# A change to a kernel

A Trainium2 kernel in Tile. Each change is traced through the code before it is run; then its result is given, and at the end why.

## The inputs

The reference program's inputs, by name, type and shape:

~~~text
x: float32 [8, 256, 128]
ctx_768: float32 [8, 512, 96]
L0_xattn_wq1: float32 [128, 1024]
L0_xattn_wk1: float32 [128, 1024]
L0_xattn_wv1: float32 [128, 1024]
L0_xattn_wo1: float32 [1024, 128]
L0_xattn_bo1: float32 [128]
L0_xattn_wq2: float32 [128, 1024]
L0_xattn_wk2: float32 [96, 1024]
L0_xattn_wv2: float32 [96, 1024]
L0_xattn_wo2: float32 [1024, 128]
L0_xattn_bo2: float32 [128]
L0_xattn_w_ff1: float32 [128, 1024]
L0_xattn_b_ff1: float32 [1024]
L0_xattn_w_ff2: float32 [512, 128]
L0_xattn_b_ff2: float32 [128]
L0_xattn_ln1_g: float32 [128]
L0_xattn_ln1_b: float32 [128]
L0_xattn_ln2_g: float32 [128]
L0_xattn_ln2_b: float32 [128]
L0_xattn_ln3_g: float32 [128]
L0_xattn_ln3_b: float32 [128]
L1_xattn_W_text: float32 [128, 128]
L1_xattn_b_text: float32 [128]
L1_xattn_W_audio: float32 [96, 128]
L1_xattn_b_audio: float32 [128]
L1_xattn_W_out: float32 [128, 128]
L1_xattn_b_out: float32 [128]
L1_xattn_g1: float32 [128]
L1_xattn_beta1: float32 [128]
L1_xattn_g2: float32 [128]
L1_xattn_beta2: float32 [128]
L1_xattn_g_out: float32 [128]
L1_xattn_beta_out: float32 [128]
L2_xattn_ln1_g: float32 [128]
L2_xattn_ln1_b: float32 [128]
L2_xattn_ln2_g: float32 [128]
L2_xattn_ln2_b: float32 [128]
L2_xattn_ln3_g: float32 [128]
L2_xattn_ln3_b: float32 [128]
L2_xattn_sa_wq: float32 [128, 128]
L2_xattn_sa_bq: float32 [128]
L2_xattn_sa_wk: float32 [128, 128]
L2_xattn_sa_bk: float32 [128]
L2_xattn_sa_wv: float32 [128, 128]
L2_xattn_sa_bv: float32 [128]
L2_xattn_sa_wo: float32 [128, 128]
L2_xattn_sa_bo: float32 [128]
L2_xattn_ca_wq: float32 [128, 128]
L2_xattn_ca_bq: float32 [128]
L2_xattn_ca_wk: float32 [128, 96]
L2_xattn_ca_bk: float32 [128]
L2_xattn_ca_wv: float32 [128, 96]
L2_xattn_ca_bv: float32 [128]
L2_xattn_ca_wo: float32 [128, 128]
L2_xattn_ca_bo: float32 [128]
L2_xattn_mlp_w1: float32 [512, 128]
L2_xattn_mlp_b1: float32 [512]
L2_xattn_mlp_w2: float32 [128, 512]
L2_xattn_mlp_b2: float32 [128]
L3_xattn_norm_w: float32 [128]
L3_xattn_wq: float32 [128, 128]
L3_xattn_wkv: float32 [96, 256]
L3_xattn_wout: float32 [128, 128]
~~~

## The kernel

This version passes the check below. Parts that the changes do not touch are left out, as marked.

~~~python
import math
from contextlib import ExitStack
import concourse.bass as bass
import concourse.tile as tile
from concourse import mybir
from concourse.masks import make_identity
from concourse._compat import with_exitstack
F32 = mybir.dt.float32
F32R = mybir.dt.float32r
I32 = mybir.dt.int32
AF = mybir.ActivationFunctionType
ALU = mybir.AluOpType
AX = mybir.AxisListType
P = 128
B = 8
S = 256
T2 = 512
D = 128
DC = 96
NH = 16
HD0 = 64
HD = 8
HP = 32
NG = 4
NB = B * S // P
QB = S // P
# ... lines 27 to 47 left out
def tile_kernel(ctx: ExitStack, tc: tile.TileContext, a: dict, out: bass.AP):
    nc = tc.nc
    PSUM = bass.MemoryType.PSUM
    const = ctx.enter_context(tc.tile_pool(name="const", bufs=1))
    small = ctx.enter_context(tc.tile_pool(name="small", bufs=4))
    mid = ctx.enter_context(tc.tile_pool(name="mid", bufs=2))
    def load(name, shape, src=None, pool=const):
        t = pool.tile(shape, F32, tag=name, name=name)
        nc.sync.dma_start(t, a[name] if src is None else src)
        return t
    x = const.tile([P, NB, D], F32, tag="x", name="x")
# ... lines 59 to 61 left out
    ident = const.tile([P, P], F32, tag="ident", name="ident")
    make_identity(nc, ident)
    identr = const.tile([P, P], F32R, tag="identr", name="identr")
    nc.vector.tensor_copy(identr, ident)
# ... lines 66 to 69 left out
    def col(name, i=0):
        return cols[:, COL0[name] + i : COL0[name] + i + 1]
    def inv_sqrt(dst, v, mul, add):
        n = v.shape[-1]
        t = small.tile([P, 16], F32, tag="ve", name="ve")
        nc.gpsimd.tensor_scalar(t[:, :n], v, mul, add, ALU.mult, ALU.add)
        nc.gpsimd.tensor_tensor(dst, t[:, :n], mhalf[:, :n], ALU.pow)
    def normed(srcs, eps=1e-5):
        n = len(srcs)
        mv = small.tile([P, 4, 2], F32, tag="mv", name="mv")
        for i, s in enumerate(srcs):
            st = small.tile([P, 6], F32, tag="st", name="st")
            nc.vector.bn_stats(st, s)
            nc.vector.bn_aggr(mv[:, i, :], st)
        rstd = small.tile([P, 4], F32, tag="rstd", name="rstd")
        inv_sqrt(rstd[:, :n], mv[:, :n, 1], 1.0, eps)
        xn = mid.tile([P, 4, D], F32, tag="xn", name="xn")
        for i, s in enumerate(srcs):
            nc.vector.tensor_scalar(
                xn[:, i, :], s, mv[:, i, 0:1], rstd[:, i : i + 1], ALU.subtract, ALU.mult
            )
        return xn
    def f32(t):
        return t.bitcast(F32)
    def mm3(dst, w, s, start=True, stop=True):
        (wh, wl), (sh, sl) = w, s
        nc.tensor.matmul(dst, wh, sh, start=start, stop=False)
        nc.tensor.matmul(dst, wh, sl, start=False, stop=False)
        nc.tensor.matmul(dst, wl, sh, start=False, stop=stop)
    l0 = ExitStack()
    w0 = l0.enter_context(tc.tile_pool(name="w0", bufs=1))
    at0 = l0.enter_context(tc.tile_pool(name="at0", bufs=2))
    dram0 = l0.enter_context(tc.tile_pool(name="dram0", bufs=2, space=bass.MemoryType.DRAM))
    pp0 = ctx.enter_context(tc.tile_pool(name="pp0", bufs=2, space=PSUM))
    ps0 = ctx.enter_context(tc.tile_pool(name="ps0", bufs=2, space=PSUM))
    pc0 = ctx.enter_context(tc.tile_pool(name="pc0", bufs=3, space=PSUM))
    po0 = ctx.enter_context(tc.tile_pool(name="po0", bufs=1, space=PSUM))
    def pr_tile(dt=F32):
        return pp0.tile([P, 512], dt, tag="pr", name="pr")
    QC = 4 * HD0
    weights0 = {}
    def load_weights0(cross, g):
        n = "2" if cross else "1"
        for s in "qkv":
            K = DC if cross and s != "q" else D
            st = w0.tile([P, QC], F32, tag="wst", name="wst", bufs=4)
# ... lines 116 to 121 left out
    def cut(pair, *index):
        return tuple(t[index] for t in pair)
# ... lines 124 to 137 left out
    khd = w0.tile([P, 2, 2, 2 * T2], F32R, tag="khd", name="khd")
    kl2 = w0.tile([P, 2, 2, 2 * T2], F32R, tag="kl2", name="kl2")
# ... lines 140 to 145 left out
    for i in range(2):
        t = w0.tile([P, QB, P], F32R, tag=f"nm_{i}", name=f"nm_{i}")
        nc.gpsimd.memset(f32(t), 0.0)
        nms.append(t)
    wos = {}
    def load_wo(cross):
        n = "2" if cross else "1"
        t = w0.tile([P, 8, D], F32, tag="wo", name="wo")
# ... lines 154 to 159 stand in the diff
            self.NT = self.T // P
            self.bo = "L0_xattn_bo2" if cross else "L0_xattn_bo1"
        def begin(self):
            b = self.b
            ln = "L0_xattn_ln2" if self.cross else "L0_xattn_ln1"
            xn = normed([x[:, b * QB + i, :] for i in range(QB)])
            tr = pr_tile()
            for i in range(QB):
                nc.tensor.transpose(tr[:, i * P : (i + 1) * P], xn[:, i, :], ident)
            hf = at0.tile([P, S], F32, tag="hf", name="hf", bufs=1)
            nc.vector.tensor_scalar(
                hf, tr[:, :S], col(ln + "_g"), col(ln + "_b"), ALU.mult, ALU.add
            )
            hh = at0.tile([P, S], F32R, tag="hh", name="hh")
            hl = at0.tile([P, S], F32R, tag="hl", name="hl")
            nc.scalar.copy(hh, hf)
            nc.gpsimd.tensor_tensor(hl, hf, f32(hh), ALU.subtract)
            self.h = self.src = (hh, hl)
            if self.cross:
                cf = at0.tile([DC, T2], F32, tag="cf", name="cf", bufs=1)
                nc.sync.dma_start(cf, a["ctxT"][:, b * T2 : (b + 1) * T2])
                ch = at0.tile([DC, T2], F32R, tag="ch", name="ch")
# ... lines 182 to 187 stand in the diff
                xb, xb, bias(self.bo).unsqueeze(1).to_broadcast([P, QB, D]), ALU.add
            )
            self.acc = at0.tile([P, S], F32, tag="acc", name="acc")
            self.oT = []
# ... lines 192 to 202 left out
        def divide(self, g):
            bc = at0.tile([P, 2, S], F32, tag="bc", name="bc", bufs=4)
            rows = self.rows.rearrange("(c j g) s -> g j c s", c=2, j=2)
            for j in range(2):
                nc.sync.dma_start(
                    bc[j * HD0 : (j + 1) * HD0], rows[g, j].unsqueeze(0).to_broadcast([HD0, 2, S])
                )
            nc.gpsimd.tensor_tensor(self.oT[g], self.oT[g], bc, ALU.mult)
        def output(self, q):
            o = pr_tile()
            for c in range(8):
                nc.tensor.matmul(
                    o[:, :D], self.oT[c // 2][:, c % 2, q * P : (q + 1) * P], wos[self.cross][:, c, :],
                    start=(c == 0), stop=(c == 7),
                )
            xb = x[:, self.b * QB + q, :]
            nc.vector.tensor_tensor(xb, o[:, :D], xb, ALU.add)
    HALVES = ((slice(0, HD0), slice(HD0, P)), (slice(HD0, P), slice(0, HD0)))
    parity = [0]
    class Quad:
        def __init__(self, job, g):
            self.job, self.g = job, g
        def before(self):
            return [self.job.begin] if self.g == 0 else []
        def project(self):
            return [self.queries] + [lambda c=c: self.keys(c) for c in range(1 if self.job.T == S else 2)]
        def queries(self):
# ... lines 230 to 236 left out
            pq = pr_tile().rearrange("p (c s) -> p c s", c=2)
# ... lines 238 to 247 left out
        def keys(self, i):
            job, T = self.job, self.job.T
            w = weights0[job.cross, "k", self.g]
            pairs = range(2) if T == S else [i]
            pk = pr_tile().rearrange("p (c t) -> p c t", t=T)
            for n, c in enumerate(pairs):
                mm3(pk[:, n], cut(w, slice(None), slice(c * P, (c + 1) * P)), job.src)
            cs = slice(pairs[0], pairs[-1] + 1)
            for j, (own, other) in enumerate(HALVES):
                kh = self.khd[own, cs, j]
                nc.scalar.copy(kh, pk[own])
                nc.vector.tensor_tensor(self.kl2[own, cs, j], pk[own], f32(kh), ALU.subtract)
                nc.sync.dma_start(f32(self.khd[other, cs, j]), f32(kh))
        def values(self, t0):
# ... lines 262 to 268 left out
        def maxima(self, c, j):
            T = self.job.T
            own = HALVES[j][0]
            at = 64 * (1 - j) + 32 * c
            per = 512 // T
            for q0 in range(0, QB, per):
                sc = ps0.tile([P, 512], F32, tag="s1", name="s1").rearrange("p (q t) -> p q t", t=T)
                for n in range(per):
                    q = q0 + n
                    nc.tensor.matmul(
                        sc[:, n], self.m1[own, c, j, q * P : (q + 1) * P], self.khd[own, c, j],
                        start=True, stop=True,
                    )
                nc.vector.tensor_reduce(
                    self.nm[:, q0 : q0 + per, at], sc, AX.X, ALU.max, negate=True
                )
        def shift(self):
            tr = pr_tile(F32R)
            for q in range(QB):
                nc.tensor.transpose(tr[:, q * P : (q + 1) * P], self.nm[:, q, :], identr)
            for j, (own, other) in enumerate(HALVES):
                nc.scalar.copy(
                    self.m2[other, :, j], f32(tr[other, :S]).unsqueeze(1).to_broadcast([HD0, 2, S])
                )
        def scores(self):
            return [lambda c=c, j=j: self.maxima(c, j) for c in range(2) for j in range(2)] + [self.shift]
        def weigh(self, c, j):
# ... lines 296 to 298 left out
            NT = self.job.NT
            pts = []
            for t0 in range(0, NT, 2):
                sc = pc0.tile([P, 2, S], F32, tag="sc", name="sc")
                for n in range(2):
                    ks = slice((t0 + n) * P, (t0 + n + 1) * P)
# ... lines 305 to 321 left out
        def attend(self, c):
            if c == 0:
                self.o = po0.tile([P, 2, S], F32, tag="o", name="o")
            NT = self.job.NT
# ... lines 326 to 358 left out
        length = 1.0
        def stages(self):
            job, g = self.job, self.g
            ahead = 1 if job.cross else 3
            parts = [
# ... lines 364 to 371 left out
            if g == 3:
                parts += [
                    (1.5, 2.0, [job.denominators] + [lambda i=i: job.divide(i) for i in range(4)]),
                    (3.0, 4.0, [lambda q=q: job.output(q) for q in range(QB)]),
                ]
            if job.b == B - 1 and not job.cross:
                parts.append((-2.0, -2.0, [lambda: load_weights0(True, g)]))
                if g == 3:
                    parts.append((4.0, 4.0, [lambda: load_wo(True)]))
            return parts
    def run(items):
        at, start = [], 0.0
        for i, item in enumerate(items):
            for n, (lo, hi, steps) in enumerate(item.stages()):
                for k, s in enumerate(steps):
                    at.append((start + lo + (hi - lo) * (k + 0.5) / len(steps), n, i, k, s))
            start += item.length
        for *_, s in sorted(at, key=lambda e: e[:4]):
# ... lines 390 to 408 stand in the diff
    qds = []
# ... lines 410 to 423 stand in the diff
    wout1 = load("L1_xattn_W_out", [D, D], pool=w1)
    wkv3 = halves("L3_xattn_wkv", DC, 0, 2 * D)
    heads = {}
    def load_heads(s, g):
        k = DC if s == "ca" else D
        n = "L2_xattn_" + s
        heads[s, g] = tuple(halves(n + w, K, g * P, P, f"{w}{g}") for w, K in (("_wq", D), ("_wk", k)))
    for g in range(NG):
        load_heads("sa", g)
    for s, k in (("sa", D), ("ca", DC)):
        n = "L2_xattn_" + s
        heads[s] = load(n + "_wv", [k, D], pool=w1), chunks(n + "_wo", 2)
    wq3 = load("L3_xattn_wq", [D, D], pool=w1)
# ... lines 437 to 452 stand in the diff
            nc.vector.tensor_scalar(f, tr[:, : n * P], g, None, ALU.mult)
        else:
            nc.vector.tensor_scalar(f, tr[:, : n * P], g, b, ALU.mult, ALU.add)
        return f
    def context(b):
        cf = at1.tile([DC, T2], F32, tag="cf1", name="cf1", bufs=2)
        nc.sync.dma_start(cf, a["ctxT"][:, b * T2 : (b + 1) * T2])
        return cf
    def add_bias(b0, n, name):
        xb = x[:, b0 : b0 + n, :]
        nc.gpsimd.tensor_tensor(xb, xb, bias(name).unsqueeze(1).to_broadcast([P, n, D]), ALU.add)
# ... lines 464 to 478 stand in the diff
            if c0 == 0:
                self.uT = at1.tile([P, 4, S], F32, tag="b4", name="uT", bufs=4)
            def columns(i):
                return cut(forward[self.gated][0][i // 4], slice(None), slice(i % 4 * P, (i % 4 + 1) * P))
            def product(pool, tag, i0):
                o = pool.tile([P, 2, S], F32, tag=tag, name=tag)
                for e in range(2):
                    mm3(o[:, e], columns(i0 + e), self.h)
                return o
            gate = product(ps0, "s1", c0 + (4 if self.gated else 0))
            lin = product(pc0, "sc", c0) if self.gated else None
            for e in range(2):
                c = c0 + e
                if not self.gated:
                    nc.scalar.activation(
                        self.uT[:, c, :], gate[:, e], AF.Gelu, bias=col("L2_xattn_mlp_b1", c)
                    )
                    continue
                g = at1.tile([P, S], F32, tag="g", name="g")
                nc.scalar.activation(
                    g, gate[:, e], AF.Gelu_apprx_tanh, bias=col("L0_xattn_b_ff1", 4 + c)
                )
                nc.vector.scalar_tensor_tensor(
                    self.uT[:, c, :], lin[:, e], col("L0_xattn_b_ff1", c), g, ALU.add, ALU.mult
                )
        def down(self, i):
            o = pr_tile()
            for c in range(4):
                nc.tensor.matmul(
                    o[:, :D], self.uT[:, c, i * P : (i + 1) * P], forward[self.gated][1][:, c, :],
                    start=(c == 0), stop=(c == 3),
                )
# ... lines 511 to 529 stand in the diff
            self.tp = at1.tile([P, QB, D], F32, tag="tp", name="tp")
            nc.vector.tensor_tensor(
                self.tp, tp[:, :QB], bias("L1_xattn_b_text").unsqueeze(1).to_broadcast([P, QB, D]), ALU.add
            )
            v = pr_tile().rearrange("p (t d) -> p t d", d=D)
            for t in range(4):
                nc.tensor.matmul(v[:, t], cf[:, t * P : (t + 1) * P], waudio, start=True, stop=True)
            self.v = at1.tile([P, 4, D], F32, tag="v1", name="v1", bufs=3)
            nc.vector.tensor_tensor(
# ... lines 539 to 550 stand in the diff
                self.sums = small.tile([P, QB], F32, tag="sums1", name="sums1")
            sc = ps0.tile([P, T2], F32, tag="s1", name="sc1")
            mm3(sc, cut(self.q, slice(None), slice(q * P, (q + 1) * P)), self.k)
            nm = small.tile([P, 1], F32, tag="nm1", name="nm1")
            nc.vector.tensor_reduce(nm, sc, AX.X, ALU.max, negate=True)
            nms = small.tile([P, 1], F32, tag="nms1", name="nms1")
            nc.vector.tensor_scalar(nms, nm, SCALE1, None, ALU.mult)
            nc.scalar.activation(
                self.pr[:, q, :], sc, AF.Exp, bias=nms, scale=SCALE1,
                accum_out=self.sums[:, q : q + 1],
            )
        def turn(self, t):
            if t == 0:
                self.pT = at1.tile([P, 4, S], F32, tag="b4", name="p1T", bufs=4)
            tr = pc0.tile([P, 2, S], F32, tag="sc", name="tr1")
            for e in range(2):
                for q in range(QB):
                    nc.tensor.transpose(
                        tr[:, e, q * P : (q + 1) * P], self.pr[:, q, (t + e) * P : (t + e + 1) * P], ident
                    )
            nc.scalar.copy(self.pT[:, t : t + 2, :], tr)
        def attend(self):
# ... lines 573 to 575 left out
            self.oT = at1.tile([D, S], F32, tag="un", name="o1T", bufs=6)
            nc.scalar.copy(self.oT, o[:, 0])
# ... lines 578 to 580 left out
        def output(self):
            b = self.b
            o = pr_tile().rearrange("p (t d) -> p t d", d=D)
            y = at1.tile([P, QB, D], F32, tag="y", name="y1")
            for q in range(QB):
                nc.tensor.matmul(o[:, q], self.oT[:, q * P : (q + 1) * P], wout1, start=True, stop=True)
                nc.vector.scalar_tensor_tensor(
                    y[:, q, :], o[:, q], self.rs[:, q : q + 1], x[:, b * QB + q, :], ALU.mult, ALU.add
                )
            yn = normed([y[:, q, :] for q in range(QB)])
            xb = x[:, b * QB : (b + 1) * QB, :]
            gain, shift = (
                bias("L1_xattn_" + n).unsqueeze(1).to_broadcast([P, QB, D]) for n in ("g_out", "beta_out")
            )
            nc.gpsimd.tensor_tensor(yn[:, :QB], yn[:, :QB], gain, ALU.mult)
# ... lines 596 to 606 stand in the diff
        nc.gpsimd.memset(t, 0.0)
        t2 = t.rearrange("p t (g a i) d -> p (t g) a i d", a=2, i=4)
        for e in range(2):
            for n in range(2):
                c = 2 * HD + 2 * n + e
                nc.gpsimd.memset(t2[:, :, e, :, c : c + 1], 1.0)
    nm2s = [w1.tile([P, QB, P], F32R, tag=f"nm2_{i}", name=f"nm2_{i}") for i in range(3)]
    for t in nm2s:
        nc.gpsimd.memset(f32(t), 0.0)
    turns = [0, 0, 0]
    def rsqrt(y, v):
        t = small.tile([P, 2 * NH], F32, tag="nt", name="nt")
        nc.vector.tensor_scalar(t.bitcast(I32), v.bitcast(I32), 1, None, ALU.logical_shift_right)
        nc.vector.tensor_scalar(y.bitcast(I32), t.bitcast(I32), -1.0, float(0x5F3759DF), ALU.mult, ALU.add)
        for _ in range(3):
# ... lines 622 to 624 left out
    class Heads8:
        def set_values(self, v, t0, n, name=None):
            dst = self.vpad.rearrange("p t (g a i) d -> p t g a i d", a=2, i=4)[:, t0 : t0 + n]
            src = v.rearrange("p t (g a i d) -> p t g a i d", g=2, a=2, i=4)
            for e in range(2):
                to = dst[:, :, :, e, :, e * HD : (e + 1) * HD]
                if name is None:
                    nc.scalar.copy(to, src[:, :, :, e])
                else:
                    b = bias(name).rearrange("p (g a i d) -> p g a i d", g=2, a=2, i=4)[:, :, e]
                    nc.vector.tensor_tensor(
                        to, src[:, :, :, e], b.unsqueeze(1).to_broadcast([P, n, 2, 4, HD]), ALU.add
                    )
        def divide(self, G):
            un = self.un[G]
            d0 = dram1.tile([P, S], F32, tag="d0", name="d0")
            nc.sync.dma_start(d0, un)
# ... lines 642 to 650 left out
            bc = at1.tile([P, S], F32, tag="bc2", name="bc2", bufs=3)
            nc.sync.dma_start(bc, d1.unsqueeze(1).to_broadcast([16, HD, S]))
            nc.gpsimd.tensor_tensor(un, un, bc, ALU.mult)
        def output(self, q):
# ... lines 655 to 663 stand in the diff
                nc.sync.dma_start(out[blk * P : (blk + 1) * P, :], y)
            else:
                residual(blk, o)
    class Job2(Heads8):
        scale, last = HD**-0.5, False
        def __init__(self, b, cross):
            self.b, self.cross, self.T = b, cross, (T2 if cross else S)
            self.NT = self.T // P
# ... lines 672 to 687 stand in the diff
            turns[0] ^= 1
            self.vpad = vpads[turns[0]]
            v = pr_tile().rearrange("p (t d) -> p t d", d=D)
# ... lines 691 to 712 stand in the diff
        def maxima(self, item, i):
            T, per = self.T, 512 // self.T
            r = slice(HP * i, HP * (i + 1))
            if i == 0:
                turns[1] += 1
                item.nm = nm2s[turns[1] % 3]
            for q0 in range(0, QB, per):
                sc = ps0.tile([P, 512], F32, tag="s1", name="s2").rearrange("p (q t) -> p q t", t=T)
                for n in range(per):
                    q = q0 + n
                    nc.tensor.matmul(
                        sc[:, n], item.q[r, q * P : (q + 1) * P], item.k[r, :], start=True, stop=True
                    )
                nc.vector.tensor_reduce(
                    item.nm[:, q0 : q0 + per, HP * i], sc, AX.X, ALU.max, negate=True
                )
# ... lines 729 to 754 stand in the diff
                sq = mid.tile([P, D], F32, tag="sq", name="sq")
                nc.scalar.activation(sq, x[:, b * QB + q, :], AF.Square, accum_out=ss[:, q : q + 1])
            rstd = small.tile([P, QB], F32, tag="rstd3", name="rstd3")
            inv_sqrt(rstd, ss, 1.0 / D, 1e-5)
            xn = mid.tile([P, 4, D], F32, tag="xn", name="xn3")
            for q in range(QB):
# ... lines 761 to 785 stand in the diff
                return t, t.rearrange("p n (h d) -> p n h d", d=HD)
            def table(t, d0, d1):
                return t[:, t0 : t0 + 2, d0:d1].unsqueeze(2).to_broadcast([P, 2, NH, d1 - d0])
            rot, rot4 = work("rot")
# ... lines 790 to 799 left out
            ss = small.tile([P, 2 * NH], F32, tag="ss", name="ss")
            nc.vector.tensor_reduce(ss.rearrange("p (n h) -> p n h", h=NH), oth4, AX.X, ALU.add)
            nc.vector.tensor_scalar(ss, ss, 1e-24, None, ALU.max)
            rn = small.tile([P, 2 * NH], F32, tag="rn", name="rn")
            rsqrt(rn, ss)
            nc.vector.tensor_tensor(
                rot4, rot4,
# ... lines 807 to 855 stand in the diff
            for i in range(4):
                r = slice(HP * i, HP * (i + 1))
                nc.gpsimd.tensor_scalar(self.qd[r, i, :], f32(q[r]), 1.0, 0.0, ALU.mult, ALU.add)
        def weigh(self, t, i2):
            sc = pc0.tile([P, 2, S], F32, tag="sc", name="sc2")
            nc.tensor.matmul(
                sc, self.k[:, t * P : (t + 1) * P], self.qd[:, 2 * i2 : 2 * i2 + 2, :], start=True, stop=True
            )
            pT = at1.tile([P, 2, S], F32, tag="p2T", name="p2T", bufs=7)
            nc.scalar.activation(pT, sc, AF.Exp, scale=self.job.scale)
            self.pT[t, i2] = pT
        def attend(self, t):
# ... lines 868 to 870 left out
            for i in range(4):
                nc.tensor.matmul(
                    job.o[i * HP : (i + 1) * HP, 0], job.vpad[:, t, NG * g + i, :],
                    self.pT[t, i // 2][:, i % 2],
                    start=(g % 2 == 0 and t == 0), stop=(g % 2 == 1 and t == job.NT - 1),
                )
            if g % 2 == 1 and t == job.NT - 1:
                un = at1.tile([P, S], F32, tag="un", name="un", bufs=6)
                nc.scalar.copy(un, job.o[:, 0])
                job.un.append(un)
        def stages(self):
            job, g = self.job, self.g
            self.pT = {}
            steps = []
            for t in range(job.NT):
                steps += [lambda t=t, i2=i2: self.weigh(t, i2) for i2 in range(2)]
# ... lines 887 to 897 stand in the diff
    items += [Group(job, g) for job in [Job2(b, c) for c in (False, True) for b in range(B)] for g in range(4)]
    items += [Forward(b0, False) for b0 in range(0, NB, QB)]
    items += [Group(job, g) for job in [Job3(b) for b in range(B)] for g in range(4)]
    run(items)
def _arrays(inputs):
    import numpy as np
    f = {k: np.asarray(v) for k, v in inputs.items()}
    arrays = {
        "x": f["x"].reshape(B * S, D),
        "ctxT": f["ctx_768"].reshape(B * T2, DC).T,
# ... lines 908 to 912 left out
    def repeated(w, at=(1, 9, 17)):
        w = w.reshape(*w.shape[:-1], NH, HD)
# ... lines 915 to 968 left out
~~~

## The check

Each version is built for the chip and then run in the instruction-level simulator with its race detector on. The run must end, and the outputs must be finite and agree with the reference within bounds. A version can fail by a data race, a semaphore race, a deadlock, NaN or inf, wrong values, a read of memory that it has not written, or a refusal by the build. The simulator fills memory that was never written with NaN and refuses most reads of bytes that still belong to an earlier tile. Tile gives a tile its slot at its first write; tiles of one tag take their slots in the order in which the code first writes them, while other ready work may be reordered; a deadlock over slots is found when the kernel is built.

## Change 1, to the kernel above

~~~diff
--- before.py
+++ after.py
@@ -154,6 +154,8 @@
         nc.sync.dma_start(t, a[f"L0_xattn_wo{n}"].rearrange("(c p) e -> p c e", p=P))
         wos[cross] = t
     load_wo(False)
+    kept = ctx.enter_context(tc.tile_pool(name="kept", bufs=1, space=bass.MemoryType.DRAM))
+    halved_context = kept.tile([B, DC, 2, T2], F32, tag="halved", name="halved")
     class Job0:
         def __init__(self, b, cross):
             self.b, self.cross, self.T = b, cross, (T2 if cross else S)
@@ -182,6 +184,8 @@
                 cl = at0.tile([DC, T2], F32R, tag="cl", name="cl")
                 nc.scalar.copy(ch, cf)
                 nc.gpsimd.tensor_tensor(cl, cf, f32(ch), ALU.subtract)
+                for e, t in enumerate((ch, cl)):
+                    nc.sync.dma_start(halved_context[b, :, e], f32(t))
                 self.src = (ch, cl)
             xb = x[:, b * QB : (b + 1) * QB, :]
             nc.gpsimd.tensor_tensor(
@@ -390,19 +394,22 @@
             s()
     run([Quad(job, g) for job in [Job0(b, c) for c in (False, True) for b in range(B)] for g in range(4)])
     l0.close()
+    wf = ctx.enter_context(tc.tile_pool(name="wf", bufs=1, reuse_waits="tile"))
+    at1 = ctx.enter_context(tc.tile_pool(name="at1", bufs=2, reuse_waits="tile"))
     w1 = ctx.enter_context(tc.tile_pool(name="w1", bufs=1, reuse_waits="tile"))
-    at1 = ctx.enter_context(tc.tile_pool(name="at1", bufs=2, reuse_waits="tile"))
     dram1 = ctx.enter_context(tc.tile_pool(name="dram1", bufs=3, space=bass.MemoryType.DRAM))
-    def halves(name, K, c0=0, n=P, tag=None):
+    def pinned(ins):
+        return tc.keep_in_program_order(ins)
+    def halves(name, K, c0=0, n=P, tag=None, pool=w1):
         st = at1.tile([P, 512], F32, tag="wst1", name="wst1")
         nc.sync.dma_start(st[:K, :n], a[name][:, c0 : c0 + n])
-        hl = w1.tile([P, 2, n], F32R, tag=tag or name, name=name)[:K]
+        hl = pool.tile([P, 2, n], F32R, tag=tag or name, name=name)[:K]
         h, l = hl[:, 0], hl[:, 1]
         nc.scalar.copy(h, st[:K, :n])
         nc.gpsimd.tensor_tensor(l, st[:K, :n], f32(h), ALU.subtract)
         return h, l
-    def chunks(name, n, tag=None):
-        t = w1.tile([P, n, D], F32, tag=tag or name, name=name)
+    def chunks(name, n, tag=None, pool=w1):
+        t = pool.tile([P, n, D], F32, tag=tag or name, name=name)
         nc.sync.dma_start(t, a[name].rearrange("(c p) e -> p c e", p=P))
         return t
     forward = {}
@@ -410,14 +417,14 @@
     def load_forward(gated):
         n = "L0_xattn_w_ff" if gated else "L2_xattn_mlp_w"
         if gated:
-            up = [halves(n + "1", D, i * 512, 512, f"big{i}") for i in range(2)]
+            up = [halves(n + "1", D, i * 512, 512, f"big{i}", wf) for i in range(2)]
         else:
-            up = [halves(n + "1", D, 0, 512)]
+            up = [halves(n + "1", D, 0, 512, pool=wf)]
             for i in range(3):
-                t = w1.tile([P, 4, S], F32R, tag=f"big{i}", name=f"qd{i}")
+                t = wf.tile([P, 4, S], F32R, tag=f"big{i}", name=f"qd{i}")
                 nc.gpsimd.memset(f32(t), 0.0)
                 qds.append(t)
-        forward[gated] = (up, chunks(n + "2", 4, "down"))
+        forward[gated] = (up, chunks(n + "2", 4, "down", wf))
     load_forward(True)
     wtext = load("L1_xattn_W_text", [D, D], pool=w1)
     waudio = load("L1_xattn_W_audio", [DC, D], pool=w1)
@@ -437,16 +444,23 @@
     wout3 = chunks("L3_xattn_wout", 2)
     cos = load("cos", [P, 4, HD], pool=w1)
     sin = load("sin", [P, 4, HD], pool=w1)
+    def pair(K, n):
+        t = at1.tile([P, 2, n], F32R, tag=f"hl{n}", name=f"hl{n}", bufs=3 if n == S else 2)[:K]
+        return t[:, 0], t[:, 1], t
     def split(src, K, n):
-        h, l = (at1.tile([P, n], F32R, tag=f"{e}{n}", name=f"{e}{n}", bufs=3 if n == S else 2)[:K] for e in "hl")
+        h, l, _ = pair(K, n)
         nc.scalar.copy(h, src)
         nc.gpsimd.tensor_tensor(l, src, f32(h), ALU.subtract)
+        return h, l
+    def context_halves(b):
+        h, l, t = pair(DC, T2)
+        nc.sync.dma_start(f32(t), halved_context[b])
         return h, l
     def transposed(src, n, g, b):
         tr = pr_tile()
         for i in range(n):
-            nc.tensor.transpose(tr[:, i * P : (i + 1) * P], src[:, i, :], ident)
-        f = at1.tile([D, n * P], F32, tag=f"f{n}", name=f"f{n}", bufs=4 - n if n < 4 else 1)
+            pinned(nc.tensor.transpose(tr[:, i * P : (i + 1) * P], src[:, i, :], ident))
+        f = at1.tile([D, n * P], F32, tag=f"f{n}", name=f"f{n}", bufs=3 if n < 4 else 1)
         if g is None:
             nc.scalar.copy(f, tr[:, : n * P])
         elif b is None:
@@ -464,15 +478,16 @@
     def residual(blk, o, dst=None):
         nc.vector.tensor_tensor(x[:, blk, :] if dst is None else dst, o, x[:, blk, :], ALU.add)
     class Forward:
-        length = 1.0
         def __init__(self, b0, gated):
             self.b0, self.gated = b0, gated
+            self.length = 5.0 if gated else 4.0
             self.ln, self.bias = (
                 ("L0_xattn_ln3", "L0_xattn_b_ff2") if gated else ("L2_xattn_ln3", "L2_xattn_mlp_b2")
             )
+        def norm(self):
+            self.xn = normed([x[:, self.b0 + i, :] for i in range(QB)])
         def begin(self):
-            xn = normed([x[:, self.b0 + i, :] for i in range(QB)])
-            f = transposed(xn, QB, col(self.ln + "_g"), col(self.ln + "_b"))
+            f = transposed(self.xn, QB, col(self.ln + "_g"), col(self.ln + "_b"))
             self.h = split(f, D, S)
             add_bias(self.b0, QB, self.bias)
         def up(self, c0):
@@ -511,19 +526,22 @@
             residual(self.b0 + i, o[:, :D])
         def stages(self):
             return [
-                (-2.0, -1.0, [self.begin]),
-                (-1.0, 0.0, [lambda c=c: self.up(c) for c in (0, 2)]),
-                (0.0, 1.0, [lambda i=i: self.down(i) for i in range(QB)]),
-            ] + ([(1.0, 1.0, [lambda: load_forward(False)])] if self.gated and self.b0 == NB - QB else [])
+                (-14.0, -14.0, [self.norm]),
+                (-9.0, -9.0, [self.begin]),
+                (-self.length, 0.0, [lambda c=c: self.up(c) for c in (0, 2)]),
+                (0.4 * self.length, self.length, [lambda i=i: self.down(i) for i in range(QB)]),
+            ] + ([(5.0, 5.0, [lambda: load_forward(False)])] if self.gated and self.b0 == NB - QB else [])
     SCALE1 = 1.0 / math.sqrt(D)
     class Single:
-        length = 1.0
         def __init__(self, b):
             self.b = b
+        length = 7.0
+        def turn_x(self):
+            b = self.b
+            self.cf = context(b)
+            self.xf = transposed(x[:, b * QB : (b + 1) * QB, :], QB, None, None)
         def project(self):
-            b = self.b
-            cf = context(b)
-            xf = transposed(x[:, b * QB : (b + 1) * QB, :], QB, None, None)
+            xf, cf = self.xf, self.cf
             tp = pr_tile().rearrange("p (t d) -> p t d", d=D)
             for q in range(QB):
                 nc.tensor.matmul(tp[:, q], xf[:, q * P : (q + 1) * P], wtext, start=True, stop=True)
@@ -539,12 +557,15 @@
                 self.v, v, bias("L1_xattn_b_audio").unsqueeze(1).to_broadcast([P, 4, D]), ALU.add
             )
         def norm(self):
-            q = transposed(normed([self.tp[:, i, :] for i in range(QB)]), QB,
-                           col("L1_xattn_g1"), col("L1_xattn_beta1"))
-            self.q = split(q, D, S)
-            k = transposed(normed([self.v[:, i, :] for i in range(4)]), 4,
-                           col("L1_xattn_g2"), col("L1_xattn_beta2"))
-            self.k = split(k, D, T2)
+            self.qn = normed([self.tp[:, i, :] for i in range(QB)])
+            self.kn = normed([self.v[:, i, :] for i in range(4)])
+        def halve(self, query):
+            if query:
+                f = transposed(self.qn, QB, col("L1_xattn_g1"), col("L1_xattn_beta1"))
+                self.q = split(f, D, S)
+            else:
+                f = transposed(self.kn, 4, col("L1_xattn_g2"), col("L1_xattn_beta2"))
+                self.k = split(f, D, T2)
         def scores(self, q):
             if q == 0:
                 self.pr = at1.tile([P, QB, T2], F32, tag="b4", name="pr1", bufs=4)
@@ -596,11 +617,13 @@
             nc.gpsimd.tensor_tensor(xb, yn[:, :QB], shift, ALU.add)
         def stages(self):
             return [
-                (-3.0, -2.0, [self.project]),
-                (-2.0, -1.0, [self.norm]),
-                (-1.0, 0.0, [lambda q=q: self.scores(q) for q in range(QB)]),
-                (0.0, 0.6, [lambda t=t: self.turn(t) for t in (0, 2)] + [self.attend]),
-                (1.0, 2.0, [self.output]),
+                (-27.0, -27.0, [self.turn_x]),
+                (-24.0, -24.0, [self.project]),
+                (-20.0, -20.0, [self.norm]),
+                (-14.0, -10.0, [lambda query=query: self.halve(query) for query in (True, False)]),
+                (-7.0, 0.0, [lambda q=q: self.scores(q) for q in range(QB)]),
+                (0.0, 6.0, [lambda t=t: self.turn(t) for t in (0, 2)] + [self.attend]),
+                (9.0, 9.0, [self.output]),
             ]
     vpads = [w1.tile([P, 4, NH, HP], F32, tag=f"vpad{i}", name=f"vpad{i}") for i in range(2)]
     for t in vpads:
@@ -655,9 +678,9 @@
             blk = self.b * QB + q
             o = pr_tile()[:, :D]
             for G in range(2):
-                nc.tensor.matmul(
+                pinned(nc.tensor.matmul(
                     o, self.un[G][:, q * P : (q + 1) * P], self.wo[:, G, :], start=(G == 0), stop=(G == 1)
-                )
+                ))
             if self.last:
                 y = at1.tile([P, D], F32, tag="y", name="y2")
                 residual(blk, o, y)
@@ -672,16 +695,17 @@
             self.name = "L2_xattn_ca" if cross else "L2_xattn_sa"
             self.s = "ca" if cross else "sa"
             self.wv, self.wo = heads[self.s]
+        def norm(self):
+            self.xn = normed([x[:, self.b * QB + i, :] for i in range(QB)])
         def begin(self):
             b = self.b
             ln = "L2_xattn_ln2" if self.cross else "L2_xattn_ln1"
-            f = transposed(normed([x[:, b * QB + i, :] for i in range(QB)]), QB,
-                           col(ln + "_g"), col(ln + "_b"))
+            f = transposed(self.xn, QB, col(ln + "_g"), col(ln + "_b"))
             self.h = self.src = split(f, D, S)
             self.f = f
             if self.cross:
                 self.f = context(b)
-                self.src = split(self.f, DC, T2)
+                self.src = context_halves(b)
             add_bias(b * QB, QB, self.name + "_bo")
             self.un = []
         def values(self):
@@ -691,22 +715,24 @@
             for t in range(self.NT):
                 nc.tensor.matmul(v[:, t], self.f[:, t * P : (t + 1) * P], self.wv, start=True, stop=True)
             self.set_values(v[:, : self.NT], 0, self.NT, self.name + "_bv")
-        def queries(self, item):
+        def project(self, item, query):
             g = item.g
             def halved(pr, mask, c, cm, tag, n):
                 hm = at1.tile([P, T2], F32R, tag="hm", name="hm", bufs=2)
                 nc.scalar.activation(
                     hm[:, :n], pr, AF.Identity, bias=col(self.name + cm, g), scale=col(mask)
                 )
-                t = at1.tile([P, n], F32R, tag=tag, name=tag, bufs=5)
+                t = at1.tile([P, n], F32R, tag=tag, name=tag, bufs=5 if n == S and query else 8)
                 nc.vector.scalar_tensor_tensor(
                     t, pr, col(self.name + c, g), f32(hm[:, :n]), ALU.add, ALU.subtract
                 )
                 return t
             wq, wk = heads[self.s, g]
-            pq = pr_tile()[:, :S]
-            mm3(pq, wq, self.h)
-            item.q = halved(pq, "maskq", "_bq", "_bqm", "q2", S)
+            if query:
+                pq = pr_tile()[:, :S]
+                mm3(pq, wq, self.h)
+                item.q = halved(pq, "maskq", "_bq", "_bqm", "q2", S)
+                return
             pk = pr_tile()[:, : self.T]
             mm3(pk, wk, self.src)
             item.k = halved(pk, "maskk", "_bk", "_bkm", "k2", self.T)
@@ -729,26 +755,27 @@
         def shift(self, item):
             tr = pr_tile(F32R)
             for q in range(QB):
-                nc.tensor.transpose(tr[:, q * P : (q + 1) * P], item.nm[:, q, :], identr)
+                pinned(nc.tensor.transpose(tr[:, q * P : (q + 1) * P], item.nm[:, q, :], identr))
             qm = at1.tile([P, S], F32R, tag="qm", name="qm", bufs=3)
             nc.vector.tensor_tensor(qm, f32(tr[:, :S]), f32(item.q), ALU.add)
             item.spread(qm)
         def before(self, item):
+            n = item.length
             parts = [
-                (-3.0, -2.0, [lambda: self.queries(item)]),
-                (-2.0, -1.0, [lambda i=i: self.maxima(item, i) for i in range(4)]),
-                (-1.0, -0.8, [lambda: self.shift(item)]),
+                (-2.8 * n, -2.0 * n, [lambda query=query: self.project(item, query) for query in (True, False)]),
+                (-1.8 * n, -0.8 * n, [lambda i=i: self.maxima(item, i) for i in range(4)]),
+                (-0.6 * n, -0.6 * n, [lambda: self.shift(item)]),
             ]
             if item.g == 0:
-                parts += [(-4.0, -3.0, [self.begin]), (-2.0, -1.0, [self.values])]
+                parts += [(-4.6 * n, -4.6 * n, [self.norm]), (-3.6 * n, -3.6 * n, [self.begin]), (-n, -n, [self.values])]
             if self.b == B - 1 and not self.cross:
-                parts.append((-2.0, -2.0, [lambda: load_heads("ca", item.g)]))
+                parts.append((-2.0 * n, -2.0 * n, [lambda: load_heads("ca", item.g)]))
             return parts
     class Job3(Heads8):
         scale, last, T, NT = math.sqrt(HD), True, T2, 4
         def __init__(self, b):
             self.b, self.wo = b, wout3
-        def begin(self):
+        def norm(self):
             b = self.b
             ss = small.tile([P, QB], F32, tag="ss3", name="ss3")
             for q in range(QB):
@@ -761,25 +788,27 @@
                 nc.gpsimd.tensor_scalar(
                     xn[:, q, :], x[:, b * QB + q, :], rstd[:, q : q + 1], None, ALU.mult
                 )
-            f = transposed(xn, QB, col("L3_xattn_norm_w"), None)
+            self.xn = xn
+        def begin(self):
+            f = transposed(self.xn, QB, col("L3_xattn_norm_w"), None)
             pq = pr_tile().rearrange("p (t d) -> p t d", d=D)
             for q in range(QB):
                 nc.tensor.matmul(pq[:, q], f[:, q * P : (q + 1) * P], wq3, start=True, stop=True)
             self.qs = at1.tile([P, QB, D], F32, tag="qs", name="qs")
             nc.scalar.copy(self.qs, pq[:, :QB])
-            self.src = split(context(b), DC, T2)
-        def keys(self):
-            turns[0] ^= 1
-            self.vpad = vpads[turns[0]]
-            self.un = []
-            self.ks = at1.tile([P, 4, D], F32, tag="v1", name="ks", bufs=3)
-            for t in range(0, 4, 2):
-                kv = pr_tile().rearrange("p (t d) -> p t d", d=2 * D)
-                for e in range(2):
-                    mm3(kv[:, e], cut(self.src, slice(None), slice((t + e) * P, (t + e + 1) * P)), wkv3)
-                nc.scalar.copy(self.ks[:, t : t + 2, :], kv[:, :, :D])
-                self.set_values(kv[:, :, D:], t, 2)
-        def rotated(self, src, t0, query, dst):
+            self.src = context_halves(self.b)
+        def keys(self, t):
+            if t == 0:
+                turns[0] ^= 1
+                self.vpad = vpads[turns[0]]
+                self.un = []
+                self.ks = at1.tile([P, 4, D], F32, tag="v1", name="ks", bufs=3)
+            kv = pr_tile().rearrange("p (t d) -> p t d", d=2 * D)
+            for e in range(2):
+                mm3(kv[:, e], cut(self.src, slice(None), slice((t + e) * P, (t + e + 1) * P)), wkv3)
+            nc.scalar.copy(self.ks[:, t : t + 2, :], kv[:, :, :D])
+            self.set_values(kv[:, :, D:], t, 2)
+        def rotated(self, src, t0, pad, query):
             src4 = src.rearrange("p n (h d) -> p n h d", d=HD)
             def work(tag):
                 t = at1.tile([P, 2, D], F32, tag=tag, name=tag)
@@ -807,49 +836,66 @@
                 rn.rearrange("p (n h) -> p n h", h=NH).unsqueeze(3).to_broadcast([P, 2, NH, HD]), ALU.mult
             )
             flat = rot.rearrange("p n (h d) -> p (n h) d", d=HD)
-            pad = pads[query]
             pad3 = pad.rearrange("p n h r -> p (n h) r")
             up = slice(1, 1 + HD)
             second, low = (slice(17, 25), slice(9, 17)) if query else (slice(9, 17), slice(17, 25))
             nc.vector.tensor_copy(pad3[:, :, up], flat)
             nc.vector.tensor_copy(pad3[:, :, second], flat)
             nc.vector.tensor_tensor(pad3[:, :, low], flat, f32(pad3[:, :, up]), ALU.subtract)
-            for i in range(2):
-                tr = pr_tile(F32R)
-                for g in range(NG):
-                    nc.tensor.transpose(
-                        tr[:, g * P : (g + 1) * P],
-                        pad[:, i, NG * g : NG * (g + 1), :].rearrange("p h r -> p (h r)"), identr,
-                    )
-                nc.vector.tensor_copy(
-                    dst[:, :, (t0 + i) * P : (t0 + i + 1) * P], f32(tr).rearrange("p (g t) -> p g t", g=NG)
-                )
-        def rotate_queries(self):
-            self.qT = at1.tile([P, NG, S], F32R, tag="b4", name="q3T", bufs=4)
-            self.rotated(self.qs, 0, True, self.qT)
-        def rotate_keys(self, t0):
-            if t0 == 0:
-                self.kT = at1.tile([P, NG, T2], F32R, tag="b8", name="k3T")
-            self.rotated(self.ks[:, t0 : t0 + 2, :], t0, False, self.kT)
+        def turn_queries(self, i):
+            if i == 0:
+                self.qT = at1.tile([P, NG, S], F32R, tag="b4", name="q3T", bufs=4)
+            tr = pr_tile(F32R)
+            for g in range(NG):
+                pinned(nc.tensor.transpose(
+                    tr[:, g * P : (g + 1) * P],
+                    pads[0][:, i, NG * g : NG * (g + 1), :].rearrange("p h r -> p (h r)"), identr,
+                ))
+            nc.vector.tensor_copy(
+                self.qT[:, :, i * P : (i + 1) * P], f32(tr).rearrange("p (g t) -> p g t", g=NG)
+            )
+        def turn_keys(self, t):
+            if t == 0:
+                self.kT = [at1.tile([P, T2], F32R, tag="k2", name="k3T", bufs=8) for _ in range(NG)]
+            tr = pr_tile(F32R)
+            for g in range(NG):
+                pinned(nc.tensor.transpose(
+                    tr[:, g * P : (g + 1) * P],
+                    pads[1 + t // 2][:, t % 2, NG * g : NG * (g + 1), :].rearrange("p h r -> p (h r)"), identr,
+                ))
+            for g in range(NG):
+                to, src = self.kT[g][:, t * P : (t + 1) * P], f32(tr[:, g * P : (g + 1) * P])
+                if g % 2:
+                    nc.scalar.copy(to, src)
+                else:
+                    nc.vector.tensor_copy(to, src)
         def assign(self, item):
-            item.k = self.kT[:, item.g, :]
+            item.k = self.kT[item.g]
             item.spread(self.qT[:, item.g, :])
         def before(self, item):
-            parts = [(-1.2, -1.2, [lambda: self.assign(item)])]
+            parts = [(-5.0, -5.0, [lambda: self.assign(item)])]
             if item.g == 0:
+                def rotate_keys(t0):
+                    self.rotated(self.ks[:, t0 : t0 + 2, :], t0, pads[1 + t0 // 2], False)
                 parts += [
-                    (-6.5, -6.5, [self.begin]), (-4.5, -4.5, [self.rotate_queries]),
-                    (-3.9, -3.9, [self.keys]), (-3.8, -2.0, [lambda t0=t0: self.rotate_keys(t0) for t0 in (0, 2)]),
+                    (-27.5, -27.5, [self.norm]),
+                    (-24.0, -24.0, [self.begin]),
+                    (-21.0, -21.0, [lambda: self.rotated(self.qs, 0, pads[0], True)]),
+                    (-22.5, -20.0, [lambda t=t: self.keys(t) for t in (0, 2)]),
+                    (-18.0, -14.0, [lambda t0=t0: rotate_keys(t0) for t0 in (0, 2)]),
+                    (-13.0, -10.0, [lambda i=i: self.turn_queries(i) for i in range(2)]),
+                    (-9.0, -6.0, [lambda t=t: self.turn_keys(t) for t in range(2)]),
+                    (-4.0, 0.0, [lambda t=t: self.turn_keys(t) for t in range(2, 4)]),
                 ]
             return parts
-    pads = {}
-    for query in (True, False):
-        pads[query] = w1.tile([P, 2, NH, HP], F32R, tag=f"pad{query:d}", name=f"pad{query:d}")
-        nc.gpsimd.memset(f32(pads[query]), 0.0)
+    pads = []
+    for i in range(3):
+        pads.append(w1.tile([P, 2, NH, HP], F32R, tag=f"pad{i}", name=f"pad{i}"))
+        nc.gpsimd.memset(f32(pads[i]), 0.0)
     class Group:
-        length = 1.0
         def __init__(self, job, g):
             self.job, self.g = job, g
+            self.length = {2: 5.0, 4: 7.0}[job.NT] if isinstance(job, Job2) else 6.0
         def spread(self, q):
             turns[2] += 1
             self.qd = qds[turns[2] % 3]
@@ -887,11 +933,11 @@
                 if t > 0:
                     steps.append(lambda t=t: self.attend(t - 1))
             steps.append(lambda: self.attend(job.NT - 1))
-            parts = job.before(self) + [(0.0, 1.0, steps)]
+            parts = job.before(self) + [(0.0, self.length, steps)]
             if g % 2 == 1:
-                parts.append((1.2, 2.0, [lambda: job.divide(g // 2)]))
+                parts.append((self.length + 1.0, self.length + 1.0, [lambda: job.divide(g // 2)]))
             if g == 3:
-                parts.append((4.0, 5.0, [lambda q=q: job.output(q) for q in range(QB)]))
+                parts.append((self.length + 11.0, self.length + 15.0, [lambda q=q: job.output(q) for q in range(QB)]))
             return parts
     items = [Forward(b0, True) for b0 in range(0, NB, QB)]
     items += [Single(b) for b in range(B)]
~~~

### Trace

1. The hunks in diff order.
   - Job0 setup: a DRAM tile `halved_context` [8, 96, 2, 512]. `Job0.begin` stores `ch` and `cl` into it.
   - Pools: a new SBUF pool `wf` for the `big{i}` and `down` tags and `L2_xattn_mlp_w1`. `pinned` is added, and `halves`/`chunks` take `pool`.
   - `pair` replaces two tiles by one `hl{n}` tile. `context_halves` loads the DRAM copy. `transposed` pins its transposes, and `f2` goes to 3 buffers.
   - `Forward`: `norm` is split from `begin`, with length 5.0 or 4.0 and new times.
   - `Single`: `turn_x`, `project`, `norm` and `halve` become separate, with length 7.0.
   - `Heads8.output`: its matmuls are pinned.
   - `Job2`: `norm` is split off, `queries` becomes `project(item, query)`, and `k2` gets 8 buffers.
   - `Job3`: `norm` and the turns are split, there are three `pads`, and keys become four `k2` tiles.
   - `Group`: lengths 5, 7 or 6, with new times for `divide` and `output`.

2. DRAM copy. The writer is `nc.sync.dma_start(halved_context[b, :, e], f32(t))` for e = 0, 1 under `if self.cross`. It runs twice per b from 0 to 7, each time 96 x 512 words. The reader is `nc.sync.dma_start(f32(t), halved_context[b])` into `[:K]` of [P, 2, 512], with K = DC = 96. Does every b get written before it is read? All cross Job0 instances lie in the first `run`, and the readers are in the second. Shapes agree, both sides are 4-byte, and DRAM to SBUF is a legal route. The Trainium skill says queue order does not order two DMAs, so a completion wait is needed. `halved_context` is a pool tile, so Tile tracks the write and the read. Closed.

3. Space per partition. `k2` was 5 x 2 KiB and `b8` 2 x 8 KiB, 26 KiB together; now `k2` is 8 x 2 KiB = 16 KiB. `pads` go from 2 x 4 to 3 x 4 KiB, and `f2` gains 1 KiB. `hl256` holds 3 x 2 KiB against 2 x 3 x 1 before, so it is equal, and `hl512` is likewise equal. The net change is about -5 KiB, so the sum gives no concern.

4. `k2` in Job3. Four tiles are first written at `turn_keys(0)`, at -9 + 3 x 0.25 = -8.25 from the job's start, and read until its fourth group ends at 24. The next job's tiles come at 24 - 8.25 = 15.75. Four plus four is eight tiles, and `bufs=8` holds them. `assign` at -5 only takes `self.kT[item.g]` as a handle; `turn_keys(3)` at -1 still precedes `weigh` at 0. `qT` lives from -12.25 to the fourth `assign` at 13, so two are live of four `b4` slots. Closed.

5. Tag `xn`. Its tiles come from `mid`, `bufs=2`: `xn = mid.tile([P, 4, D], F32, tag="xn", name="xn")`. The diff leaves that line alone. Before, `normed` and the transposes that read it were traced together. Now `norm` writes `self.xn` and `begin` reads it 5 units later. Do two slots suffice among the forwards? Forward i starts at 5i, so its norm is at 5i - 14 and its begin at 5i - 9. Norm i+1 falls at 5i - 9, tied with begin i, and the sort puts part 0 first. The tiles of i and i+1 are then live, which is two. The next norm is 5 later, after begin i. Forwards alone fit.

6. The join with `Single`. The eight gated forwards take starts 0, 5, ..., 35, so `Single(0)` starts at 40. Its norm is at 40 - 20 = 20 and makes two tiles:
   - `self.qn = normed(...)`
   - `self.kn = normed(...)`

   `halve` runs over (-14, -10) in two steps: -13 and -11, giving 27 for the query and 29 for the key. Forward 5 has norm at 11 and begin at 16. Forward 6 has norm at 16 and begin at 21. Forward 7 has norm at 21 and begin at 26. The first writes of `xn` in code order are therefore F5 (11), F6 (16), qn0 and kn0 (20), F7 (21), then qn1 and kn1 (27).

7. Slots for that list. F5 and F6 hold both slots.
   - `begin` of F5 at 16 releases one, and qn0 takes it.
   - kn0 needs F6's slot, which `begin` of F6 at 21 releases. Only the trace order is late, and that `begin` needs nothing from kn0, so reordering resolves it.
   - F7's tile then needs qn0 or kn0 released.

   The only readers of `qn` and `kn` are the transposes in `halve`, at 27 and 29.

8. Can `halve` of `Single(0)` run ahead of `begin` of F7? Both go through `transposed`, which starts with `tr = pr_tile()`, tag `pr`, 2 buffers. `begin` of F7 is at 26 and `halve(True)` at 27, so F7's `pr` tile must be first written before the query's. That first write is `nc.tensor.transpose(tr[...], src[:, i, :], ident)` with `src` = F7's `xn`. So:
   - F7's `xn` write waits for qn0 or kn0 to be released.
   - The release waits for the transposes of `halve(True)` or `halve(False)`.
   - Their `pr` tiles wait for F7's `pr` tile to be first written.
   - That waits for F7's `xn`.

   The chain closes on itself. A free `pr` slot does not break it, because tiles of one tag take their first writes in code order.

9. Is there another way out? F7's `xn` cannot precede qn0, being later in the same tag. `qn` has no reader besides `halve`. Float rounding does not matter, since 26 and 27 are a whole unit apart and 20 and 21 likewise. `pinned` is meant to hold these transposes in program order too. How `keep_in_program_order` works is not printed, but the cycle in step 8 does not need it.

10. `v1` in `Single`, 3 buffers. v is written at -24, and `attend` at 5 lies four periods of 7 later; `attend`'s matmuls are left out. If it reads `self.v`, v of b+3 would be traced at -3, before that `attend`. The scheduler could still run `attend` first, since `turn` uses `pc0` and the printed `scores` uses `ps0`. No cycle is shown there.

11. `Single`'s own steady state with `xn`: `output` of an earlier job also takes an `xn` tile. It waits for a `halve` traced later, but nothing in that `halve` needs the waiting tile, since `o` is drained into `y` before `normed`. That resolves by reordering, unlike step 8.

12. Forecast. The fault is in the slot order of `xn` and `pr` where the last gated `Forward` meets the first `Single`. It depends only on the fixed trace times, so it holds on every schedule and appears when the build allocates slots, before any value could be wrong. The DRAM copy, `k2` and space checks leave nothing earlier. The version is expected to fail with a deadlock over slots at the build.

Verdict before the run: it deadlocks (chance of passing: 5 in 100).

### Result

The version deadlocked.

~~~text
DeadlockException: Deadlock detected!
Tile qd0_11401 (needed by I-11402, InstMemset from kernel.py::425) is waiting for a slot of tag 'big0' of pool 'wf' (bufs=1); all of that tag's slots are held by L0_xattn_w_ff1_10447.
Tile qd1_11403 (needed by I-11404, InstMemset from kernel.py::425) is waiting for a slot of tag 'big1' of pool 'wf' (bufs=1); all of that tag's slots are held by L0_xattn_w_ff1_10452.
Tile L2_xattn_mlp_w2_11407 (needed by I-11408, InstDMACopy from kernel.py::413) is waiting for a slot of tag 'down' of pool 'wf' (bufs=1); all of that tag's slots are held by L0_xattn_w_ff2_10455.
Tile L2_xattn_ca_wq_14494 (needed by I-14495, InstTensorCopy from kernel.py::408) is waiting for a slot of tag '_wq0' of pool 'w1' (bufs=1); all of that tag's slots are held by L2_xattn_sa_wq_10470.
Tile wst1_14600 (needed by I-14601, InstDMACopy from kernel.py::405) is waiting for a slot of tag 'wst1' (without tag= or offset=, a tile's tag is its name) of pool 'at1' (bufs=2); all of that tag's slots are held by wst1_14492, wst1_14497.
Tile L2_xattn_ca_wk_14499 (needed by I-14500, InstTensorCopy from kernel.py::408) is waiting for a slot of tag '_wk0' of pool 'w1' (bufs=1); all of that tag's slots are held by L2_xattn_sa_wk_10475.
Tile xn_11026 (needed by I-11027, InstTensorScalarPtr from kernel.py::88) is waiting for a slot of tag 'xn' (without tag= or offset=, a tile's tag is its name) of pool 'mid' (bufs=2); all of that tag's slots are held by xn_10990, xn_11010.
Tile cf1_11409 (needed by I-11410, InstDMACopy from kernel.py::473) is waiting for a slot of tag 'cf1' (without tag= or offset=, a tile's tag is its name) of pool 'at1' (bufs=2); all of that tag's slots are held by cf1_11133, cf1_11285.
If the tiles on a line above must be live at the same time, raise bufs= for their tag or give some of them another tag.
  line 1011, in kernel: with tile.TileContext(nc) as tc:
~~~

## Trying a fix

Step 8 found it: `xn_11026` fits F7's tile, and `xn_10990` and `xn_11010` fit `qn` and `kn`. These two need their own slots. Separately, at time 494 the last `Forward.norm` sorts before the last cross `output`, so it reads `x` too early; it must come later.

~~~diff
--- before.py
+++ after.py
@@ -75,5 +75,5 @@
         nc.gpsimd.tensor_scalar(t[:, :n], v, mul, add, ALU.mult, ALU.add)
         nc.gpsimd.tensor_tensor(dst, t[:, :n], mhalf[:, :n], ALU.pow)
-    def normed(srcs, eps=1e-5):
+    def normed(srcs, eps=1e-5, pool=mid):
         n = len(srcs)
         mv = small.tile([P, 4, 2], F32, tag="mv", name="mv")
@@ -84,5 +84,5 @@
         rstd = small.tile([P, 4], F32, tag="rstd", name="rstd")
         inv_sqrt(rstd[:, :n], mv[:, :n, 1], 1.0, eps)
-        xn = mid.tile([P, 4, D], F32, tag="xn", name="xn")
+        xn = pool.tile([P, 4, D], F32, tag="xn", name="xn")
         for i, s in enumerate(srcs):
             nc.vector.tensor_scalar(
@@ -527,5 +527,5 @@
         def stages(self):
             return [
-                (-14.0, -14.0, [self.norm]),
+                (-11.0, -11.0, [self.norm]),
                 (-9.0, -9.0, [self.begin]),
                 (-self.length, 0.0, [lambda c=c: self.up(c) for c in (0, 2)]),
@@ -558,6 +558,6 @@
             )
         def norm(self):
-            self.qn = normed([self.tp[:, i, :] for i in range(QB)])
-            self.kn = normed([self.v[:, i, :] for i in range(4)])
+            self.qn = normed([self.tp[:, i, :] for i in range(QB)], pool=at1)
+            self.kn = normed([self.v[:, i, :] for i in range(4)], pool=at1)
         def halve(self, query):
             if query:
~~~

F7's `xn` no longer waits for `halve`, while `qn` and `kn` recycle two `at1` slots in order. They cost 4 KiB in the second phase, where the change freed about 5. The last `Forward.norm` moves to 497, after `output` at 494, and two `mid` slots still suffice at `Job3`. The main risk is `v1`: three slots serve tiles that live 29 units at period 7, which is harmless only if the left-out lines of `attend` take no `pr` tile. Chance of passing: 77 in 100.

The patched version passed the check.

The pass confirms that giving `qn` and `kn` two `at1` slots lets the build order the program. It does not test the move to `-11.0` alone; the 494 tie rests on the code. The patched version was not run on a chip. The patch cures the fault. It gives up about 4 KiB per partition and, for each `Forward`, three of the five units between `norm` and `begin`. The forecast's `v1` risk guessed at left-out `attend` lines.

## Why change 1 failed

The deciding rule is Tile's stated one: tiles of one tag take their first writes in code order. It applies to `xn` and to `pr` alike, and reordering other ready work cannot break a cycle made of both.

Before the change, the norm and the transposes that read it stood in one step. No later norm's `xn` could be traced between the write and its last read.

The build stops during ordering, so no program exists.

A second fault lay behind it, by the code. Tile keeps the order in which conflicting accesses are traced, and does not know which order was meant. `run` sorts equal times by the index of the stage. The last cross group starts at 473, and its second `output` step is at 473 + 18 + 3 = 494, as stage 5. The last `Forward` starts at 508, and its `norm` is at 508 - 14 = 494, as stage 0. The norm would therefore read block 15 of `x` before that residual is added. The failed build never reached this.

The trace in hindsight. Steps 6 to 8 decided it: the times 16, 20, 21, 26, 27 and 29 recount.

Step 10 is false in "lies four periods of 7 later": -24 to 5 is 29, and four periods are 28, so the `v` of b+4, at 4, also precedes that `attend`. The step rested on left-out `attend` lines. The message lists no `v1` wait, and the patched version passed with `v1` still at three slots, so no deadlock came of it there.

The trace checked times at the join of gated `Forward` and `Single`, but not at the join of cross `Job2` and the second `Forward`, where the tie at 494 stands.

Step 9 left `keep_in_program_order` open without needing it. The failed build left step 11 and the DRAM copy untested. The patched version passed with the DRAM copy in it, but its `qn` and `kn` no longer share slots with the `xn` tile of `output`, so the wait of step 11 is gone there and stays untested.

To carry over. When a tile's write and its last read are split into separately timed steps, list the tag's first writes in code order, the joins of item kinds included, and check that no holder's release needs a tile of another tag that must be first written after one whose first write depends on the waiter. At each join, also check that every read of shared data is traced after the last write meant for it, ties included.
